# A change to a kernel

A Trainium2 kernel in raw Bass. Each change is traced through the code before it is run; then its result is given, and at the end why.

## The inputs

From the reference program:

~~~python
kernel_name = 'mk_sandwich_d1_jaxref_r4_b998a3'
~~~

The reference program's inputs, by name, type and shape:

~~~text
L0_attn_x: float32 [2, 2048, 256]
L0_attn_in_proj_W: float32 [2048, 256]
L0_attn_in_proj_b: float32 [2048]
L0_attn_conv_w: float32 [512, 4]
L0_attn_conv_b: float32 [512]
L0_attn_dyn_W: float32 [96, 512]
L0_attn_dyn_b: float32 [96]
L0_attn_dt_c: float32 [32]
L0_attn_selB_W: float32 [64, 512]
L0_attn_selC_W: float32 [64, 512]
L0_attn_seldt_W: float32 [32, 512]
L0_attn_beta_W: float32 [32, 512]
L0_attn_beta_b: float32 [32]
L0_attn_rg_W: float32 [32, 512]
L0_attn_rg_b: float32 [32]
L0_attn_ug_W: float32 [32, 512]
L0_attn_ug_b: float32 [32]
L0_attn_Q_W: float32 [1024, 512]
L0_attn_out_W: float32 [256, 512]
L0_attn_D: float32 [512]
L0_attn_rms_w: float32 [256]
L0_attn_gn_w: float32 [512]
L0_attn_gn_b: float32 [512]
L0_ffn_Wr: float32 [256, 8]
L0_ffn_W1: float32 [8, 256, 1024]
L0_ffn_b1: float32 [8, 1024]
L0_ffn_W2: float32 [8, 1024, 256]
L0_ffn_b2: float32 [8, 256]
~~~

## The kernel

This version passes the check below. Parts that the changes do not touch are left out, as marked.

~~~python
from contextlib import ExitStack
import concourse.bass as bass
from concourse import mybir
F32 = mybir.dt.float32
U32 = mybir.dt.uint32
ALU = mybir.AluOpType
ACT = mybir.ActivationFunctionType
AX = mybir.AxisListType
P = 128
B, S, DM, DI, H, HD = 2, 2048, 256, 512, 32, 16
L = S // P
KM, KI = DM // P, DI // P
NCH = S // 512
NSM = 11
E, FF = 8, 1024
FT = FF // P
NV = KI * NCH
NF = NCH * 2 * FT
KR1, KR2, WR = 3, 5, 4
UNITS = [14 + 9 * i // 4 for i in range(L + 1)]
C_CW, C_CB, C_BV, C_BZ, C_D, C_GW, C_GB, C_RMS = 0, 16, 20, 24, 28, 32, 36, 40
NCOL = 42
def build(nc, x, wv, wz, wk, wq, wsm, wo, cols, bk_row, bsm_row, dtc_row, rope, ident_d, group_d,
          wr, w1, b1, w2, b2, out):
    with ExitStack() as ctx:
        def sb(name, shape, dt=F32):
            return ctx.enter_context(nc.sbuf_tensor(name, shape, dt))
        def sem(name):
            return ctx.enter_context(nc.semaphore(name))
        kz = sb("kz", [P, 17408])
        uT = sb("uT", [P, KI * S])
        xnT = sb("xnT", [P, KM, S])
        wshare = sb("wshare", [P, 4608])
        wz_s = sb("wz_s", [P, KM, DI])
        wo_s = sb("wo_s", [P, KI, DM])
        coef = sb("coef", [P, 11 * 512])
        work = sb("work", [P, 7680])
        col = sb("col", [P, NCOL])
        bk_s = sb("bk_s", [1, 2 * DI])
        bsm_s = sb("bsm_s", [P, NSM * H])
        dtc_s = sb("dtc_s", [P, H])
        ident = sb("ident", [P, P])
        group = sb("group", [P, P])
        onerow = sb("onerow", [1, P])
        endf = sb("endf", [P, 12 * H])
        small = sb("small", [P, 576])
        wr_s = sb("wr_s", [P, KM, E])
        idx = sb("idx", [1, 8], U32)
        b2_s = sb("b2_s", [P, 2, DM])
        kap_d = nc.dram_tensor("kap_d", (L, P, 2 * DI), F32).ap()
        x1_d = nc.dram_tensor("x1_d", (P, L, DM), F32).ap()
        ps = ctx.enter_context(nc.psum_tensor("ps", [P, 8, 512], F32))
        def k_ring(slot):
            return kz[:, slot * 1024:(slot + 1) * 1024].rearrange("p (i n) -> p i n", i=2)
        def k1(i):
            return k_ring(i % KR1)
        def k2_slot(j):
            return (0, 2, 1, 3, 4)[j % KR2]
        def k2(j):
            return k_ring(k2_slot(j))
        y_tok = kz[:, 5120:13312].rearrange("p (j n) -> p j n", j=L)
        hid = kz[:, 3072:5120]
        x2T = kz[:, 5120:9216].rearrange("p (k t) -> p k t", k=KM)
        x1_back = kz[:, 5120:9216].rearrange("p (j d) -> p j d", j=L)
        w1_r = [kz[:, 9216 + 1024 * r:9728 + 1024 * r].rearrange("p (k n) -> p k n", k=KM) for r in range(WR)]
        w2_r = [kz[:, 9728 + 1024 * r:10240 + 1024 * r].rearrange("p (f n) -> p f n", f=2) for r in range(WR)]
        r_tok = kz[:, 13312:17408].rearrange("p (j d) -> p j d", j=L)
        VB = 19 * P
        vbuf = [work[:, i * VB:(i + 1) * VB].rearrange("p (j c) -> p j c", c=P) for i in range(2)]
        sall = coef[:].rearrange("p (q j h) -> p q j h", q=NSM, j=L)
        sall_j = coef[:].rearrange("p (q j h) -> p j q h", q=NSM, j=L)
        uT3 = uT[:].rearrange("p (g t) -> p g t", g=KI)
        x_in = uT[:, 0:L * DM].rearrange("p (j d) -> p j d", j=L)
        x_c = uT[:, L * DM:2 * L * DM].rearrange("p (j d) -> p j d", j=L)
        x_re = coef[:, 0:L * DM].rearrange("p (j d) -> p j d", j=L)
        x1_tok = x_re
        wv_s = wshare[:, 0:KM * DI].rearrange("p (k n) -> p k n", k=KM)
        wsm_s = wshare[:, KM * DI:KM * DI + KI * NSM * H].rearrange("p (k n) -> p k n", k=KI)
        wk_s = wshare[:, 2560:4608].rearrange("p (k i n) -> p k i n", k=KM, i=2)
        wq_s = wshare[:, 0:4096].rearrange("p (k i n) -> p k i n", k=KI, i=2)
        cf = coef[:].rearrange("p (q j h) -> p q j h", q=11, j=L)
        G_, H_, RHO, CV, CVS = 0, 4, 8, 9, 10
        PSt = work[:, 0:3072].rearrange("p (a c n) -> p a c n", a=2, c=3)
        tmp = work[:, 3072:7680]
        mt = work[:, 0:3072].rearrange("p (c o g i) -> p c o g i", o=2, g=KI, i=3)
        st6 = small[:, 0:96].rearrange("p (j s) -> p j s", s=6)
        mv = small[:, 96:128].rearrange("p (j s) -> p j s", s=2)
        mean1, rs1 = small[:, 128:144], small[:, 144:160]
        t0, t1, t2 = small[:, 160:176], small[:, 176:192], small[:, 192:208]
        gst6 = small[:, 208:304].rearrange("p (g n s) -> p g n s", g=KI, n=NCH)
        gmv = small[:, 304:312].rearrange("p (g s) -> p g s", s=2)
        gq = small[:, 312:320].rearrange("p (g s) -> p g s", s=2)
        gA, gB, gt = small[:, 320:324], small[:, 324:328], small[:, 328:332]
        gsb = small[:, 332:340].rearrange("p (g s) -> p g s", s=2)
        pool_j = small[:, 340:372].rearrange("p (k j) -> p k j", k=KM)
        pooled = small[:, 372:374]
        lg, mx8, wrow, wbc = small[0:1, 376:384], small[0:1, 384:392], small[0:1, 392:396], small[:, 396:398]
        eps5, eps6 = small[:, 398:399], small[:, 399:400]
        b1_s = small[:, 400:416].rearrange("p (e f) -> p e f", e=2)
        spc = small[:, 416:448]
        sp_t = small[:, 448:480]
        rs2, m2 = small[:, 480:496], small[:, 496:512]
        one_c = small[:, 512:513]
        dd, nb = small[:, 544:560], small[:, 560:576]
        nb1 = mean1
        x_loaded = sem("x_loaded")
        xr_loaded = sem("xr_loaded")
        wa_loaded = sem("wa_loaded")
        wq_loaded = sem("wq_loaded")
        wk_loaded = sem("wk_loaded")
        eb_loaded = sem("eb_loaded")
        w_loaded = [sem(f"w_loaded{r}") for r in range(WR)]
        k_stored = [sem(f"k_stored{r}") for r in range(KR1)]
        k_loaded = [sem(f"k_loaded{r}") for r in range(KR2)]
        x1_ready = sem("x1_ready")
        gn_ready = sem("gn_ready")
        yn_ready = sem("yn_ready")
        xl_ready = sem("xl_ready")
        ln_ready = sem("ln_ready")
        rn_ready = sem("rn_ready")
        fin_ln = sem("fin_ln")
        fn_ready = sem("fn_ready")
        x1_stored = sem("x1_stored")
        x1_loaded = sem("x1_loaded")
        k_ready = sem("k_ready")
        out_stored = sem("out_stored")
        xc_ready = sem("xc_ready")
        xt_ready = sem("xt_ready")
        xt_done = sem("xt_done")
        v_ready = sem("v_ready")
        v_done = sem("v_done")
        conv_done = sem("conv_done")
        u_ready = sem("u_ready")
        sm_ready = sem("sm_ready")
        sm_done = sem("sm_done")
        hd_vec = sem("hd_vec")
        hd_act = sem("hd_act")
        st_vec = sem("st_vec")
        st_act = sem("st_act")
# ... lines 140 to 146 left out
        mt_ready = sem("mt_ready")
        scan_done = sem("scan_done")
        start_ready = sem("start_ready")
        start_used = sem("start_used")
# ... lines 151 to 178 left out
        vec_chain = sem("vec_chain")
        act_chain = sem("act_chain")
        def szb(i):
            return work[:, (i % 2) * 512:(i % 2 + 1) * 512]
        def y2(n):
            return work[:, 2048 + (n % 2) * 2048:2048 + (n % 2 + 1) * 2048].rearrange("p (g t) -> p g t", g=KI)
        def hbuf(i):
            return hid[:, (i % 4) * 512:(i % 4 + 1) * 512]
        def k_stored_count(b, i):
            return 16 * (b * len(range(i % KR1, L - 3, KR1)) + i // KR1 + 1)
        def k_loaded_count(b, j):
            per = len([q for q in range(3, L) if q % KR2 == j % KR2])
            return 16 * (b * per + len([q for q in range(3, j + 1) if q % KR2 == j % KR2]))
        def HS(n):
            return work[:, n * 512:(n + 1) * 512].rearrange("p (j h) -> p j h", j=L)
        block = ctx.enter_context(nc.Block())
        @block.sync
        def _(sp):
            def load(dst, src):
                sp.dma_start(dst, src).then_inc(consts_loaded, 16)
            def load_x(b):
                if b > 0:
                    sp.wait_ge(y2_ready, b * NV)
                sp.dma_start(x_in, x[b].rearrange("(c j) d -> c j d", j=L)).then_inc(x_loaded, 16)
            def load_wa(b):
                if b > 0:
                    sp.wait_ge(kq_ready, b * 2 * L)
                sp.dma_start(wv_s, wv.rearrange("(k p) n -> p k n", p=P)).then_inc(wa_loaded, 16)
                sp.dma_start(wsm_s, wsm.rearrange("(k p) n -> p k n", p=P)).then_inc(wa_loaded, 16)
                sp.dma_start(wk_s, wk.rearrange("(k p) i n -> p k i n", p=P)).then_inc(wk_loaded, 16)
            def load_rope(b):
                if b > 0:
                    sp.wait_ge(kq_used, b * 2 * L)
                sp.dma_start(HS(14), rope[:]).then_inc(rope_loaded, 16)
            def choose_experts(b):
                sp.wait_ge(idx_ready, b + 1)
                chosen = []
                for e in range(2):
                    ex = sp.value_load(idx[0:1, e:e + 1], min_val=0, max_val=E - 1)
                    chosen.append(ex)
                    sp.dma_start(b1_s[:, e], b1[bass.ds(ex, 1)].rearrange("e p f -> p (e f)")
                                 ).then_inc(eb_loaded, 16)
                    sp.dma_start(b2_s[:, e], b2[bass.ds(ex, 1)].to_broadcast([P, DM])).then_inc(eb_loaded, 16)
                return chosen
            def load_pairs(b, chosen, first, last):
                for p in range(first, last):
                    if p >= WR:
                        sp.wait_ge(d_done, b * NF + 2 * (p - WR) + 2)
                    f = 2 * (p % FT)
                    ex, f = chosen[f // FT], f % FT
                    sp.dma_start(w1_r[p % WR], w1[bass.ds(ex, 1)].rearrange("e (k p) n -> p (e k) n", p=P)
                                 [:, :, f * P:(f + 2) * P]).then_inc(w_loaded[p % WR], 16)
                    sp.dma_start(w2_r[p % WR], w2[bass.ds(ex, 1)].rearrange("e (f p) n -> p (e f) n", p=P)
                                 [:, f:f + 2, :]).then_inc(w_loaded[p % WR], 16)
            def pairs_for(units):
                return min(max((units - 1) // 2 + WR, WR), NF // 2)
            load_x(0)
            load(ident[:], ident_d[:])
            load(col[:], cols[:])
            load_wa(0)
            load(bk_s[:], bk_row[:])
            load(bsm_s[:], bsm_row.to_broadcast([P, NSM * H]))
            load(dtc_s[:], dtc_row.to_broadcast([P, H]))
            load(wz_s[:], wz.rearrange("(k p) n -> p k n", p=P))
            load(wo_s[:], wo.rearrange("(k p) n -> p k n", p=P))
# ... lines 244 to 288 left out
        def _(pe):
            mm, tr = nc.tensor.matmul, nc.tensor.transpose
            def normed_x(b):
                for j in range(L):
                    pe.wait_ge(xc_ready, b * L + j + 1)
                    if j >= 2:
                        pe.wait_ge(xt_done, b * L + j - 1)
                    for k in range(KM):
                        t = tr(ps[:, 4 + j % 2, k * P:(k + 1) * P], x_c[:, j, k * P:(k + 1) * P], ident[:])
                    t.then_inc(xt_ready, 1)
            def values(b):
                pe.wait_ge(wa_loaded, b * 32 + 32)
                pe.wait_ge(xt_done, b * L + L)
                for i in range(KI * NCH):
                    g, n = i // NCH, i % NCH
                    if i >= 4:
                        pe.wait_ge(v_done, b * NV + i - 3)
                    for k in range(KM):
                        t = mm(ps[:, i % 4, :], wv_s[:, k, g * P:(g + 1) * P], xnT[:, k, n * 512:(n + 1) * 512],
                               start=(k == 0), stop=(k == KM - 1))
                    t.then_inc(v_ready, 1)
            def head_projections(b):
                pe.wait_ge(u_ready, b * KI + KI)
                for j in range(L):
                    if j >= 2:
                        pe.wait_ge(sm_done, b * L + j - 1)
                    for k in range(KI):
                        t = mm(ps[:, 6 + j % 2, 0:NSM * H], uT3[:, k, j * P:(j + 1) * P], wsm_s[:, k, :],
                               start=(k == 0), stop=(k == KI - 1))
                    t.then_inc(sm_ready, 1)
            def token_u(b, i, j):
                if i >= 2:
                    pe.wait_ge(ut_used, 2 * L * b + i - 1)
                if i == L:
                    pe.wait_ge(mt_ready, b * 2 + 2)
                for g in range(KI):
                    t = tr(ps[:, (2 if i < L else 4) + i % 2, g * P:(g + 1) * P], uT3[:, g, j * P:(j + 1) * P], ident[:])
                t.then_inc(ut_ready, 1)
            def keys(b):
                pe.wait_ge(v_done, b * NV + KI * NCH)
                pe.wait_ge(wk_loaded, b * 16 + 16)
                for i in range(L):
                    j = L - 1 - i
                    token_u(b, i, j)
                    if i >= 1:
                        pe.wait_ge(kq_used, 2 * L * b + i)
                    for c in range(2):
                        o = ps[:, c, :]
                        for k in range(KM):
                            mm(o, xnT[:, k, j * P:(j + 1) * P], wk_s[:, k, c, :], start=(k == 0), stop=False)
                        t = mm(o, onerow[:], bk_s[:, c * DI:(c + 1) * DI], start=False, stop=True)
                    t.then_inc(kq_ready, 1)
                    if b > 0:
                        experts(b - 1, UNITS[i], UNITS[i + 1])
            def turn_ends(b):
                pe.wait_ge(kq_used, 2 * L * b + L)
                pe.wait_ge(ut_used, 2 * L * b + L)
                for o in range(2):
                    pe.wait_ge(end_ready, b * 2 + o + 1)
                    if o:
                        pe.wait_ge(mt_ready, b * 2 + 1)
                    for c in range(3):
                        for g in range(KI):
                            t = tr(ps[:, (3 * o + c) % 4, g * P:(g + 1) * P],
                                   tmp[:, 1536 * o + c * 512 + g * P:1536 * o + c * 512 + (g + 1) * P], ident[:])
                    t.then_inc(end_turned, 1)
            def turn_starts(b):
                pe.wait_ge(scan_done, b + 1)
                hist = tmp[:, 3072:4608].rearrange("p (c g i) -> p i g c", g=KI, i=3)
                for o in range(2):
                    for g in range(KI):
                        t = tr(ps[:, 6 + o, g * P:(g + 1) * P], hist[:, o, g, 0:P], ident[:])
                t.then_inc(start_ready, 1)
            def turn_y(b, j):
                pe.wait_ge(kq_used, 2 * L * b + L + j + 1)
                if j >= 2:
                    pe.wait_ge(yt_done, b * L + j - 1)
                else:
                    pe.wait_ge(start_used, b + 1)
                for g in range(KI):
                    for i in range(2):
                        t = mm(ps[:, 6 + j % 2, g * P:(g + 1) * P], k2(j)[:, i, g * P:(g + 1) * P], ident[:],
                               start=(i == 0), stop=(i == 1))
                t.then_inc(yt_ready, 1)
            def queries(b):
                pe.wait_ge(wq_loaded, b * 16 + 16)
                pe.wait_ge(mt_ready, b * 2 + 2)
                token_u(b, L, 0)
                for j in range(L):
                    if j + 1 < L:
                        token_u(b, L + j + 1, j + 1)
                    if j >= 2:
                        pe.wait_ge(kq_used, 2 * L * b + L + j - 1)
                    for c in range(2):
                        for k in range(KI):
                            t = mm(ps[:, 2 * (j % 2) + c, :], uT3[:, k, j * P:(j + 1) * P], wq_s[:, k, c, :],
                                   start=(k == 0), stop=(k == KI - 1))
                    t.then_inc(kq_ready, 1)
                    if j == 0:
                        turn_starts(b)
                    if j >= 2:
                        turn_y(b, j - 2)
                turn_y(b, L - 2)
                turn_y(b, L - 1)
            def group_sums(b):
                pe.wait_ge(yt_done, b * L + L)
                pe.wait_ge(gq_ready, b + 1)
                mm(ps[:, 6, 0:8], group[:], gq.rearrange("p g s -> p (g s)"),
                   start=True, stop=True).then_inc(gsum_ready, 1)
            def gates_and_output(b):
                pe.wait_ge(kq_used, 2 * L * b + 2 * L)
                pe.wait_ge(ut_used, 2 * L * b + 2 * L)
                def z(n):
                    for g in range(KI):
                        i = n * KI + g
                        if i >= 4:
                            pe.wait_ge(sz_ready, b * NV + i - 3)
                        for k in range(KM):
                            t = mm(ps[:, i % 4, :], wz_s[:, k, g * P:(g + 1) * P],
                                   xnT[:, k, n * 512:(n + 1) * 512], start=(k == 0), stop=(k == KM - 1))
                        t.then_inc(z_ready, 1)
                z(0)
                for n in range(NCH):
                    if n + 1 < NCH:
                        z(n + 1)
                    pe.wait_ge(y2_ready, b * NV + (n + 1) * KI)
# ... lines 415 to 422 left out
            def turn_x2(b):
                for j in range(L):
                    pe.wait_ge(x2_ready, b * L + j + 1)
                    if j >= 2:
                        pe.wait_ge(x2t_done, b * L + j - 1)
                    for k in range(KM):
                        t = tr(ps[:, 6 + j % 2, k * P:(k + 1) * P], r_tok[:, j, k * P:(k + 1) * P], ident[:])
                    t.then_inc(x2t_ready, 1)
            def router(b):
                pe.wait_ge(x2t_done, b * L + L)
                pe.wait_ge(pooled_ready, b + 1)
                for k in range(KM):
                    t = mm(ps[0:1, 6, 0:E], pooled[:, k:k + 1], wr_s[:, k, :], start=(k == 0), stop=(k == KM - 1))
                t.then_inc(logit_ready, 1)
                pe.wait_ge(wrow_ready, b + 1)
                mm(ps[:, 7, 0:2], onerow[:], wrow[:, 0:2], start=True, stop=True).then_inc(wb_ready, 1)
            def experts(b, first, last):
                def up(i):
                    f = i % (2 * FT)
                    p, r, n = i // 2, i // 2 % WR, i // (2 * FT)
                    if i == 0:
                        pe.wait_ge(eb_loaded, b * 64 + 64)
                    pe.wait_ge(w_loaded[r], 32 * (b * (NF // 2 // WR) + p // WR + 1))
                    if i >= 2:
                        pe.wait_ge(h_done, b * NF + i - 1)
                    for k in range(KM):
                        t = mm(ps[:, 4 + i % 2, :], w1_r[r][:, k, (f % 2) * P:(f % 2 + 1) * P],
                               x2T[:, k, n * 512:(n + 1) * 512], start=(k == 0), stop=(k == KM - 1))
                    t.then_inc(h_ready, 1)
                def down(i):
                    f = i % (2 * FT)
                    p, r, n = i // 2, i // 2 % WR, i // (2 * FT)
                    pe.wait_ge(h_done, b * NF + i + 1)
                    pe.wait_ge(w2s_ready, b * (NF // 2) + p + 1)
                    if f == 0 and n > 0:
                        pe.wait_ge(f_used, b * NCH + n)
                    for q in range(4):
                        t = mm(ps[:, 6 + q // 2, (q % 2) * DM:(q % 2 + 1) * DM], hbuf(i)[:, q * P:(q + 1) * P],
                               w2_r[r][:, f % 2, :], start=(f == 0 and q % 2 == 0), stop=(f == 2 * FT - 1),
                               skip_group_check=True)
                    t.then_inc(d_done, 1)
                for i in range(first, last):
                    up(i)
                    if i >= 1:
                        down(i - 1)
                if last == NF:
                    down(NF - 1)
# ... lines 470 to 489 left out
        @block.scalar
        def _(act):
            n_chain = [0]
            af = nc.scalar.activation
            def link(ins):
                n_chain[0] += 1
                ins.then_inc(act_chain, 1)
                act.wait_ge(act_chain, n_chain[0])
            def root(b, k, dst, src, eps):
                act.wait_ge(st_vec, b * 5 + k)
                af(dst, src, ACT.Sqrt, bias=eps).then_inc(st_act, 1)
            def normed_x(b):
                root(b, 1, t1, mv[:, :, 1], eps5)
                root(b, 2, t1, t0, eps6)
                for j in range(L):
                    act.wait_ge(xt_ready, b * L + j + 1)
                    for k in range(KM):
                        t = af(xnT[:, k, j * P:(j + 1) * P], ps[:, 4 + j % 2, k * P:(k + 1) * P], ACT.Copy,
                               scale=col[:, C_RMS + k:C_RMS + k + 1])
                    t.then_inc(xt_done, 1)
            def values_and_u(b):
                for g in range(KI + 1):
                    if g < KI:
                        if g >= 2:
                            act.wait_ge(conv_done, b * KI + g - 1)
                        for n in range(NCH):
                            i = g * NCH + n
                            act.wait_ge(v_ready, b * NV + i + 1)
                            af(vbuf[g % 2][:, 3 + 4 * n:7 + 4 * n, :],
                               ps[:, i % 4, :].rearrange("p (j c) -> p j c", c=P),
                               ACT.Identity, bias=col[:, C_BV + g:C_BV + g + 1]).then_inc(v_done, 1)
                    if g >= 1:
                        act.wait_ge(conv_done, b * KI + g)
                        af(uT3[:, g - 1, :], uT3[:, g - 1, :], ACT.Silu).then_inc(u_ready, 1)
            def heads(b):
                act.wait_ge(hd_vec, b * 5 + 1)
                for t, src in ((HS(0), sall[:, 0]), (HS(1), sall[:, 3]), (sp_t, dtc_s[:])):
                    link(af(t, src, ACT.Abs))
                    link(af(t, t, ACT.Exp, scale=-1.0))
                    af(t, t, ACT.Ln, bias=one_c).then_inc(hd_act, 1)
                af(sall[:, 8:11], sall[:, 8:11], ACT.Sigmoid).then_inc(hd_act, 1)
                act.wait_ge(hd_vec, b * 5 + 2)
                af(HS(4), HS(3), ACT.Abs).then_inc(hd_act, 1)
                act.wait_ge(hd_vec, b * 5 + 3)
                af(HS(9), HS(9), ACT.Ln).then_inc(hd_act, 1)
                act.wait_ge(hd_vec, b * 5 + 4)
                af(HS(9), HS(9), ACT.Tanh, scale=0.5).then_inc(hd_act, 1)
                act.wait_ge(hd_vec, b * 5 + 5)
                af(work[:, 12 * 512:15 * 512], work[:, 9 * 512:12 * 512], ACT.Sqrt).then_inc(hd_act, 1)
            def passes(b):
                act.wait_ge(end_ready, b * 2 + 2)
                for o in range(2):
                    act.wait_ge(end_turned, b * 2 + o + 1)
                    for i in range(3):
                        t = af(mt[:, :, o, :, i].rearrange("p c g -> p g c"),
                               ps[:, (3 * o + i) % 4, :].rearrange("p (g c) -> p g c", g=KI), ACT.Copy)
                    t.then_inc(mt_ready, 1)
                if b > 0:
                    experts(b - 1, UNITS[L], NF)
                    last_root(b - 1)
                    act.wait_ge(out_stored, 16 * b)
                for j in range(L):
                    act.wait_ge(yt_ready, b * L + j + 1)
                    af(y_tok[:, j], ps[:, 6 + j % 2, :], ACT.Copy).then_inc(yt_done, 1)
            def gates_and_norms(b):
                root(b, 3, gt, gt, eps5)
                act.wait_ge(xr_loaded, b * 16 + 16)
                for n in range(NCH):
                    for g in range(KI):
                        i = n * KI + g
                        act.wait_ge(z_ready, b * NV + i + 1)
                        if i >= 2:
                            act.wait_ge(y2_ready, b * NV + i - 1)
                        af(szb(i), ps[:, i % 4, :], ACT.Silu, bias=col[:, C_BZ + g:C_BZ + g + 1]
                           ).then_inc(sz_ready, 1)
                        if i == 0:
                            act.wait_ge(gn_ready, b + 1)
                        yn = y_tok[:, 4 * n:4 * n + 4, g * P:(g + 1) * P]
                        af(yn, yn, ACT.Identity, scale=gA[:, g:g + 1], bias=gB[:, g:g + 1]).then_inc(yn_ready, 1)
                    for j in range(4 * n, 4 * n + 4):
                        af(r_tok[:, j], x_re[:, j], ACT.Identity, scale=rs1[:, j:j + 1], bias=nb1[:, j:j + 1]
                           ).then_inc(xl_ready, 1)
                root(b, 4, t1, mv[:, :, 1], eps5)
                act.wait_ge(ln_ready, b * 2 + 1)
                for j in range(L):
                    af(r_tok[:, j], r_tok[:, j], ACT.Identity, scale=rs2[:, j:j + 1], bias=nb[:, j:j + 1]
                       ).then_inc(rn_ready, 1)
                root(b, 5, t1, mv[:, :, 1], eps5)
                act.wait_ge(ln_ready, b * 2 + 2)
                for j in range(L + 2):
                    if j < L:
                        af(r_tok[:, j], x1_tok[:, j], ACT.Identity, scale=rs2[:, j:j + 1], bias=nb[:, j:j + 1]
                           ).then_inc(x2_ready, 1)
                    if j >= 2:
                        act.wait_ge(x2t_ready, b * L + j - 1)
                        for k in range(KM):
                            t = af(x2T[:, k, (j - 2) * P:(j - 1) * P], ps[:, 6 + j % 2, k * P:(k + 1) * P], ACT.Identity,
                                   accum_out=pool_j[:, k, j - 2:j - 1])
                        t.then_inc(x2t_done, 1)
            def router(b):
                act.wait_ge(idx_ready, b + 1)
                af(wrow[:, 2:3], wrow[:, 3:4], ACT.Exp).then_inc(st_act, 1)
            def experts(b, first, last):
                def evict(n):
                    act.wait_ge(d_done, b * NF + (n + 1) * 2 * FT)
                    for q in range(2):
                        t = af(r_tok[:, 4 * n + 2 * q:4 * n + 2 * q + 2, :],
                               ps[:, 6 + q, :].rearrange("p (j d) -> p j d", j=2), ACT.Copy)
                    t.then_inc(f_used, 1)
                for i in range(first, last):
                    f = i % (2 * FT)
                    p, r, n = i // 2, i // 2 % WR, i // (2 * FT)
                    if i == 0:
                        act.wait_ge(eb_loaded, b * 64 + 64)
                        act.wait_ge(wbc_ready, b + 1)
                    if i % 2 == 0:
                        act.wait_ge(w_loaded[r], 32 * (b * (NF // 2 // WR) + p // WR + 1))
                        af(w2_r[r], w2_r[r], ACT.Copy, scale=wbc[:, f // FT:f // FT + 1]).then_inc(w2s_ready, 1)
                    act.wait_ge(h_ready, b * NF + i + 1)
                    if i >= 4:
                        act.wait_ge(d_done, b * NF + i - 3)
                    af(hbuf(i), ps[:, 4 + i % 2, :], ACT.Gelu, bias=b1_s[:, f // FT, f % FT:f % FT + 1]
                       ).then_inc(h_done, 1)
                    if f == 0 and n > 0:
                        evict(n - 1)
                if last == NF:
                    evict(NCH - 1)
            def last_root(b):
                act.wait_ge(fin_vec, b + 1)
                af(t1, mv[:, :, 1], ACT.Sqrt, bias=eps5).then_inc(fin_act, 1)
                act.wait_ge(fin_ln, b + 1)
                for j in range(L):
                    af(r_tok[:, j], r_tok[:, j], ACT.Identity, scale=rs2[:, j:j + 1], bias=nb[:, j:j + 1]
                       ).then_inc(fn_ready, 1)
            act.wait_ge(consts_loaded, 16 * 9)
# ... lines 625 to 637 left out
        def _(dve):
            n_chain = [0]
            v = nc.vector
            def link(ins):
                n_chain[0] += 1
                ins.then_inc(vec_chain, 1)
                dve.wait_ge(vec_chain, n_chain[0])
            tt, tsc = v.tensor_tensor, v.tensor_scalar
            def stt(o, a, s1, c, op0, op1):
                return v.scalar_tensor_tensor(out=o, in0=a, scalar=s1, in1=c, op0=op0, op1=op1)
            MUL, ADD, SUB, MAX = ALU.mult, ALU.add, ALU.subtract, ALU.max
            def after(n):
                dve.wait_ge(vec_chain, n)
            def mark(ins):
                n_chain[0] += 1
                ins.then_inc(vec_chain, 1)
                return n_chain[0]
            def stats(j, src):
                return mark(v.bn_stats(st6[:, j, :], src))
            def moments(seen):
                mean, var = mv[:, :, 0], mv[:, :, 1]
                after(seen)
                a = mark(tt(mean, st6[:, :, 1], st6[:, :, 4], ADD))
                d = mark(tt(dd, st6[:, :, 1], st6[:, :, 4], SUB))
                q = mark(tt(var, st6[:, :, 2], st6[:, :, 5], ADD))
                after(d)
                d = mark(stt(dd, dd, 0.25, dd, MUL, MUL))
                after(a)
                mark(tsc(mean, mean, 0.5, None, MUL))
                after(d)
                return stt(var, var, 1.0 / DM, dd, MUL, ADD)
            def inverse_std(b, k, seen):
                moments(seen).then_inc(st_vec, 1)
                dve.wait_ge(st_vec, b * 5 + k)
                dve.wait_ge(st_act, b * 6 + k)
                link(v.reciprocal(rs2, t1))
                stt(nb, mv[:, :, 0], -1.0, rs2, MUL, MUL).then_inc(ln_ready, 1)
            def normed_x(b):
# ... lines 676 to 685 left out
                dve.wait_ge(st_act, b * 6 + 2)
                link(v.reciprocal(t2, t1))
                link(tt(t2, t2, rs1, MUL))
                for j in range(L):
                    tsc(x_c[:, j, :], x_in[:, j, :], mv[:, j, 0:1], t2[:, j:j + 1], SUB, MUL).then_inc(xc_ready, 1)
                link(stt(nb1, mv[:, :, 0], -1.0, rs1, MUL, MUL))
            def convolution(b):
                for g in range(KI):
                    dve.wait_ge(v_done, b * NV + (g + 1) * NCH)
                    V, acc = vbuf[g % 2], uT3[:, g, :].rearrange("p (j c) -> p j c", c=P)
                    link(v.memset(V[:, 0:3, 0:1], 0.0))
                    link(v.tensor_copy(V[:, 0:3, 1:P], V[:, L:L + 3, 0:P - 1]))
                    w = lambda k: col[:, C_CW + 4 * g + k:C_CW + 4 * g + k + 1]
                    link(tsc(acc, V[:, 3:19, :], w(3), col[:, C_CB + g:C_CB + g + 1], MUL, ADD))
                    for k in (2, 1):
                        link(stt(acc, V[:, k:k + L, :], w(k), acc, MUL, ADD))
                    stt(acc, V[:, 0:L, :], w(0), acc, MUL, ADD).then_inc(conv_done, 1)
                    dve.wait_ge(conv_done, b * KI + g + 1)
            def heads(b):
# ... lines 705 to 723 left out
                link(v.reciprocal(HS(5), HS(5)))
                link(tt(HS(5), HS(5), spc.unsqueeze(1).to_broadcast([P, L, H]), MUL))
                link(tt(HS(5), HS(5), HS(1), ADD))
                link(stt(HS(6), HS(5), 0.5, HS(0), MUL, MUL))
# ... lines 728 to 771 left out
                link(tt(HS(1), HS(1), HS(5), MUL))
                link(v.tensor_copy(work[:, 3072:3584 + 512].rearrange("p (q j h) -> p q j h", q=2, j=L)[:, :, 0], work[:, 0:1024].rearrange("p (q j h) -> p q j h", q=2, j=L)[:, :, 0]))
                for j in range(1, L):
                    o = work[:, 3072:4096].rearrange("p (q j h) -> p q j h", q=2, j=L)
                    prod = work[:, 1024:1088].rearrange("p (q h) -> p q h", q=2)
                    link(tt(prod, o[:, :, j - 1], HS(0)[:, j:j + 1].to_broadcast([P, 2, H]), MUL))
                    link(tt(HS(3)[:, 0], o[:, 1, j - 1], HS(1)[:, j], MUL))
                    link(tt(HS(3)[:, 1], o[:, 0, j - 1], HS(1)[:, j], MUL))
                    link(tt(o[:, 0, j], prod[:, 0], HS(3)[:, 0], SUB))
                    link(tt(o[:, 1, j], prod[:, 1], HS(3)[:, 1], ADD))
                C, Sn = HS(6), HS(7)
                link(v.memset(HS(8)[:, L - 1], 1.0))
# ... lines 784 to 802 left out
                for c in range(2):
                    link(tt(ef[:, :, c], ef[:, :, 2], HS(5)[:, 0:1].to_broadcast([P, 4, H]), MUL))
            def by_head(ap, n):
                return ap.rearrange("p i (h d) -> p i h d", h=H) if n else ap.rearrange("p (h d) -> p h d", h=H)
            def wide(ap):
                return ap.unsqueeze(len(ap.shape)).to_broadcast([*ap.shape, HD])
            def pass_1(b):
                X = tmp[:, 0:2048].rearrange("p (a i n) -> p a i n", a=2, i=2)
                g = tmp[:, 2048:3072].rearrange("p (a n) -> p a n", a=2)
                Z = tmp[:, 3072:4096].rearrange("p (a n) -> p a n", a=2)
                vs = [tmp[:, 4096:4608], wshare[:, 2048:2560]]
                R = wshare[:, 0:2048].rearrange("p (a i n) -> p a i n", a=2, i=2)
                at = {}
                def rotate(i, a):
                    if i >= 1:
                        dve.wait_ge(k_ready, b * L + i)
                    K = by_head(ps[:, 0:2, :], 1)
                    if a == 0:
                        dve.wait_ge(kq_ready, 2 * L * b + i + 1)
                        at["r0"] = mark(tt(by_head(R[:, 0], 1), K, wide(cf[:, G_:G_ + 2, L - 1 - i]), MUL))
                    else:
                        tt(by_head(R[:, 1], 1), K, wide(cf[:, G_ + 2:G_ + 4, L - 1 - i]), MUL).then_inc(kq_used, 1)
                def rotated(i):
                    after(at["r0"])
                    dve.wait_ge(kq_used, 2 * L * b + i + 1)
                    if i >= KR1:
                        dve.wait_ge(k_stored[i % KR1], k_stored_count(b, i - KR1))
                    tt(k1(i), R[:, :, 0], R[:, :, 1], ADD).then_inc(k_ready, 1)
                def value(i):
                    dve.wait_ge(ut_ready, 2 * L * b + i + 1)
                    if i >= 2:
                        after(at["z"])
                    tt(by_head(vs[i % 2], 0), by_head(ps[:, 2 + i % 2, :], 0), wide(cf[:, CVS, L - 1 - i]), MUL).then_inc(ut_used, 1)
                def summed():
                    after(at["z"])
                    at["sum"] = mark(tt(PSt[:, :, 2], PSt[:, :, 2], Z, ADD))
                rotate(0, 0)
                rotate(0, 1)
                value(0)
                rotated(0)
                rotate(1, 0)
                k = k1(0)
                dve.wait_ge(k_ready, b * L + 1)
                at["x"] = mark(tt(X, k.unsqueeze(2).to_broadcast([P, 2, 2, DI]),
                                  k.unsqueeze(1).to_broadcast([P, 2, 2, DI]), MUL))
                rotate(1, 1)
                value(1)
                after(at["x"])
                mark(tsc(PSt[:, 0, 0], X[:, 0, 0], -1.0, 1.0, MUL, ADD))
                mark(tsc(PSt[:, 1, 1], X[:, 1, 1], -1.0, 1.0, MUL, ADD))
                mark(tsc(PSt[:, 0, 1], X[:, 0, 1], -1.0, None, MUL))
                at["p"] = mark(tsc(PSt[:, 1, 0], X[:, 1, 0], -1.0, None, MUL))
                dve.wait_ge(ut_used, 2 * L * b + 1)
                at["z"] = at["sum"] = mark(tt(PSt[:, :, 2], k, vs[0].unsqueeze(1).to_broadcast([P, 2, DI]), MUL))
                rotated(1)
                for i in range(1, L):
                    k = k1(i)
                    kb = k.unsqueeze(1).to_broadcast([P, 2, 2, DI])
                    more = i + 1 < L
                    after(at["p"])
                    dve.wait_ge(k_ready, b * L + i + 1)
                    at["x"] = mark(tt(X, PSt[:, :, 0:2], kb, MUL))
                    if i >= 2:
                        summed()
                    if more:
                        rotate(i + 1, 0)
                    after(at["x"])
                    at["g"] = mark(tt(g, X[:, :, 0], X[:, :, 1], ADD))
                    if more:
                        rotate(i + 1, 1)
                    after(at["g"])
                    at["x"] = mark(tt(X, g.unsqueeze(2).to_broadcast([P, 2, 2, DI]), kb, MUL))
                    if more:
                        rotated(i + 1)
                    after(at["x"])
                    at["p"] = mark(tt(PSt[:, :, 0:2], PSt[:, :, 0:2], X, SUB))
                    if more:
                        value(i + 1)
                    dve.wait_ge(ut_used, 2 * L * b + i + 1)
                    after(at["sum"])
                    at["z"] = mark(tt(Z, g, vs[i % 2].unsqueeze(1).to_broadcast([P, 2, DI]), MUL))
                summed()
                after(at["sum"])
            def chunk_scan(b):
                ef = endf[:].rearrange("p (o a c h) -> p o a c h", o=2, a=2, c=3)
                for o in range(2):
                    X = tmp[:, o * 1536:o * 1536 + 3072].rearrange("p (a c n) -> p a c n", a=2, c=3)
                    for a in range(2):
                        link(tt(by_head(X[:, a], 1), by_head(PSt[:, a], 1), wide(ef[:, o, a]), MUL))
                    tt(X[:, 0], X[:, 0], X[:, 1], ADD).then_inc(end_ready, 1)
                    dve.wait_ge(end_ready, b * 2 + o + 1)
                hist = tmp[:, 3072:4608].rearrange("p (c g i) -> p c g i", g=KI, i=3)
                prod = small[:, 520:544].rearrange("p (o g i) -> p o g i", o=2, g=KI)
                link(v.memset(hist, 1.0))
                link(v.memset(hist[:, 0, :, 0:2], 0.0))
                dve.wait_ge(mt_ready, b * 2 + 2)
                for c in range(P - 1):
                    link(tt(prod, mt[:, c], hist[:, c].unsqueeze(1).to_broadcast([P, 2, KI, 3]), MUL))
                    link(v.tensor_reduce(hist[:, c + 1, :, 0:2].rearrange("p g o -> p o g"), prod, AX.X, ADD))
                v.tensor_copy(hist[:, 0, :, 2], hist[:, 1, :, 2]).then_inc(scan_done, 1)
                dve.wait_ge(scan_done, b + 1)
            def pass_2(b):
                st = work[:, 0:1024].rearrange("p (i n) -> p i n", i=2)
                sr = work[:, 1024:2048].rearrange("p (i n) -> p i n", i=2)
                Y = tmp[:, 0:1024].rearrange("p (i n) -> p i n", i=2)
                e, vh = tmp[:, 1024:1536], tmp[:, 1536:2048]
                X = tmp[:, 2048:4096].rearrange("p (a i n) -> p a i n", a=2, i=2)
                at = {}
                def value(j):
                    dve.wait_ge(ut_ready, 2 * L * b + L + j + 1)
                    if j >= 1:
                        after(at["e"])
                    tt(by_head(vh, 0), by_head(ps[:, 4 + j % 2, :], 0), wide(cf[:, CV, j]), MUL).then_inc(ut_used, 1)
                def turn(j, i):
                    after(at["st"])
                    at["o"] = mark(tt(by_head(X[:, i], 1), by_head(st, 1), wide(cf[:, H_ + 2 * i:H_ + 2 * i + 2, j]), MUL))
                def turned(j):
                    after(at["o"])
                    at["o"] = mark(tt(X[:, :, 0], X[:, :, 0], X[:, :, 1], ADD))
                def query(j):
                    after(at["o"])
                    dve.wait_ge(kq_ready, 2 * L * b + L + j + 1)
                    tt(k2(j), X[:, :, 0], ps[:, 2 * (j % 2):2 * (j % 2) + 2, :], MUL).then_inc(kq_used, 1)
                dve.wait_ge(start_ready, b + 1)
                v.tensor_copy(st, ps[:, 6:8, :]).then_inc(start_used, 1)
                value(0)
                dve.wait_ge(start_used, b + 1)
                at["st"] = n_chain[0]
                for j in range(L):
                    k = k2(j)
                    after(at["st"])
                    if j >= 3:
                        dve.wait_ge(k_loaded[j % KR2], k_loaded_count(b, j))
                    mark(tt(by_head(sr[:, 0], 0), by_head(st[:, 0], 0), wide(cf[:, RHO, j]), MUL))
                    at["sr"] = mark(tt(by_head(sr[:, 1], 0), by_head(st[:, 1], 0), wide(cf[:, RHO, j]), MUL))
                    if j >= 1:
                        turn(j - 1, 0)
                    after(at["sr"])
                    at["y"] = mark(tt(Y, k, sr, MUL))
                    if j >= 1:
                        turn(j - 1, 1)
                    after(at["y"])
                    at["e"] = mark(tt(e, Y[:, 0], Y[:, 1], ADD))
                    if j >= 1:
                        turned(j - 1)
                    after(at["e"])
                    dve.wait_ge(ut_used, 2 * L * b + L + j + 1)
                    at["e"] = mark(tt(e, vh, e, SUB))
                    if j >= 1:
                        query(j - 1)
                    after(at["e"])
                    at["y"] = mark(tt(Y, k, e.unsqueeze(1).to_broadcast([P, 2, DI]), MUL))
                    after(at["y"])
                    at["st"] = mark(tt(st, sr, Y, ADD))
                    if j + 1 < L:
# ... lines 958 to 966 left out
            def group_stats(b, n):
                dve.wait_ge(yt_done, b * L + 4 * n + 4)
                for g in range(KI):
                    link(v.bn_stats(gst6[:, g, n, :], y_tok[:, 4 * n:4 * n + 4, g * P:(g + 1) * P]))
# ... lines 971 to 987 left out
            def residual(b, n):
                for j in range(4 * n, 4 * n + 4):
                    dve.wait_ge(xl_ready, b * L + j + 1)
                    dve.wait_ge(o_ready, b * L + j + 1)
                    tt(r_tok[:, j], r_tok[:, j], ps[:, 4 + j % 2, 0:DM], ADD).then_inc(o_used, 1)
                    if j > 0:
                        dve.wait_ge(o_used, b * L + j)
                        seen = stats(j - 1, r_tok[:, j - 1])
                if n == NCH - 1:
                    dve.wait_ge(o_used, b * L + L)
                    seen = stats(L - 1, r_tok[:, L - 1])
                return seen
            def gates_and_norms(b):
                def gated(i):
                    return work[:, 1024 + (i % 2) * 512:1536 + (i % 2) * 512]
                def gate(i):
                    n, g = i // KI, i % KI
                    dve.wait_ge(yn_ready, b * NV + i + 1)
                    if i >= 2:
                        dve.wait_ge(y2_ready, b * NV + i - 1)
                    return mark(tt(gated(i).rearrange("p (j c) -> p j c", c=P),
                                   y_tok[:, 4 * n:4 * n + 4, g * P:(g + 1) * P],
                                   szb(i).rearrange("p (j c) -> p j c", c=P), MUL))
                def skip(i):
                    n, g = i // KI, i % KI
                    stt(y2(n)[:, g, :], uT3[:, g, n * 512:(n + 1) * 512], col[:, C_D + g:C_D + g + 1], gated(i), MUL, ADD).then_inc(y2_ready, 1)
                for n in range(NCH):
                    if n >= 2:
                        dve.wait_ge(o_ready, b * L + 4 * (n - 1))
                    for g in range(KI):
                        t = gate(KI * n + g)
                        if g > 0:
                            after(t - 1)
                            skip(KI * n + g - 1)
                    after(t)
                    skip(KI * n + KI - 1)
                    if n >= 1:
# ... lines 1025 to 1034 left out
            def router(b):
                dve.wait_ge(x2t_done, b * L + L)
                link(v.tensor_reduce(pooled, pool_j, AX.X, ADD))
                tsc(pooled, pooled, 1.0 / S, None, MUL).then_inc(pooled_ready, 1)
                dve.wait_ge(pooled_ready, b + 1)
# ... lines 1040 to 1053 left out
            def expert_norm(b):
# ... lines 1055 to 1059 left out
                for j in range(L):
                    dve.wait_ge(f_used, b * NCH + j // 4 + 1)
                    t = mark(tt(r_tok[:, j], r_tok[:, j], b2c, ADD))
                    if j > 0:
                        after(t - (2 if j > 1 else 1))
                        stats(j - 1, r_tok[:, j - 1])
                after(t)
                moments(stats(L - 1, r_tok[:, L - 1])).then_inc(fin_vec, 1)
                dve.wait_ge(fin_vec, b + 1)
# ... lines 1069 to 1097 left out
def program(nc, arrays):
    def dram(name, a):
        return nc.dram_tensor(f"in_{name}", a.shape, F32, kind="ExternalInput").ap()
    args = {name: dram(name, a) for name, a in arrays.items()}
    out = nc.dram_tensor("out", (B, S, DM), F32, kind="ExternalOutput").ap()
    build(nc, **args, out=out)
# ... lines 1104 to 1109 left out
    def by_component(w):
        return np.moveaxis(w.reshape(-1, 2, w.shape[-1]), 1, 0)
    def tiles(v):
        return v.reshape(-1, P).T
# ... lines 1114 to 1139 left out
~~~

## The check

Each version is built for the chip and then run in the instruction-level simulator with its race detector on. The run must end, and the outputs must be finite and agree with the reference within bounds. A version can fail by a data race, a semaphore race, a deadlock, NaN or inf, wrong values, a read of memory that it has not written, or a refusal by the build. The simulator fills memory that was never written with NaN and refuses most reads of bytes that still belong to an earlier tile. The race detector takes semaphore waits and drains, with what follows from them, as order. Queue order serves between TensorE's matmuls and transposes, except in the row-tile case below; on another engine it does not order a compute instruction's write after an earlier compute instruction's read, whatever the distance. It also counts as data races, when nothing orders them, two engines on one PSUM bank and 32-partition quadrant, reads included; two matmuls from different row tiles of one tiling mode into one bank and quadrant; and two Pool instructions in which different Q7 cores both read or both write the same 16 partitions, the cores being counted from each operand's start partition. A wait on an engine's compute instruction covers its earlier compute instructions. Most reads of SBUF or PSUM bytes last written under another tensor's name are refused, padding included.

## Change 1, to the kernel above

~~~diff
--- before.py
+++ after.py
@@ -82,7 +82,11 @@
         G_, H_, RHO, CV, CVS = 0, 4, 8, 9, 10
         PSt = work[:, 0:3072].rearrange("p (a c n) -> p a c n", a=2, c=3)
         tmp = work[:, 3072:7680]
-        mt = work[:, 0:3072].rearrange("p (c o g i) -> p c o g i", o=2, g=KI, i=3)
+        NB, NS = 16, P // 16
+        mt = work[:, 0:3072].rearrange("p (o i m) -> p o i m", o=2, i=3)
+        mts = work[:, 0:3072].rearrange("p (o i q s) -> p o i q s", o=2, i=3, s=NS)
+        starts = tmp[:, 3072:4096].rearrange("p (o m) -> p o m", o=2)
+        firsts = tmp[:, 4096:4288].rearrange("p (m q) -> p m q", m=3)
         st6 = small[:, 0:96].rearrange("p (j s) -> p j s", s=6)
         mv = small[:, 96:128].rearrange("p (j s) -> p j s", s=2)
         mean1, rs1 = small[:, 128:144], small[:, 144:160]
@@ -354,10 +358,9 @@
                     t.then_inc(end_turned, 1)
             def turn_starts(b):
                 pe.wait_ge(scan_done, b + 1)
-                hist = tmp[:, 3072:4608].rearrange("p (c g i) -> p i g c", g=KI, i=3)
                 for o in range(2):
                     for g in range(KI):
-                        t = tr(ps[:, 6 + o, g * P:(g + 1) * P], hist[:, o, g, 0:P], ident[:])
+                        t = tr(ps[:, 6 + o, g * P:(g + 1) * P], starts[:, o, g * P:(g + 1) * P], ident[:])
                 t.then_inc(start_ready, 1)
             def turn_y(b, j):
                 pe.wait_ge(kq_used, 2 * L * b + L + j + 1)
@@ -541,8 +544,7 @@
                 for o in range(2):
                     act.wait_ge(end_turned, b * 2 + o + 1)
                     for i in range(3):
-                        t = af(mt[:, :, o, :, i].rearrange("p c g -> p g c"),
-                               ps[:, (3 * o + i) % 4, :].rearrange("p (g c) -> p g c", g=KI), ACT.Copy)
+                        t = af(mt[:, o, i], ps[:, (3 * o + i) % 4, :], ACT.Copy)
                     t.then_inc(mt_ready, 1)
                 if b > 0:
                     experts(b - 1, UNITS[L], NF)
@@ -891,15 +893,43 @@
                         link(tt(by_head(X[:, a], 1), by_head(PSt[:, a], 1), wide(ef[:, o, a]), MUL))
                     tt(X[:, 0], X[:, 0], X[:, 1], ADD).then_inc(end_ready, 1)
                     dve.wait_ge(end_ready, b * 2 + o + 1)
-                hist = tmp[:, 3072:4608].rearrange("p (c g i) -> p c g i", g=KI, i=3)
-                prod = small[:, 520:544].rearrange("p (o g i) -> p o g i", o=2, g=KI)
-                link(v.memset(hist, 1.0))
-                link(v.memset(hist[:, 0, :, 0:2], 0.0))
+                M = mts
+                blocks = KI * NB
+                prod = [tmp[:, 384 * m:384 * (m + 1)].rearrange("p (o i q) -> p o i q", o=2, i=3) for m in range(2)]
+                part = tmp[:, 768:896].rearrange("p (o q) -> p o q", o=2)
+                link(v.memset(firsts[:, 2], 1.0))
+                f4 = firsts.rearrange("p m (g k) -> p g k m", g=KI)
+                m4 = M[:, :, :, :, NS - 1].rearrange("p o i (g k) -> p o g k i", g=KI)
+                mark(v.memset(f4[:, :, 0, 0:2], 0.0))
                 dve.wait_ge(mt_ready, b * 2 + 2)
-                for c in range(P - 1):
-                    link(tt(prod, mt[:, c], hist[:, c].unsqueeze(1).to_broadcast([P, 2, KI, 3]), MUL))
-                    link(v.tensor_reduce(hist[:, c + 1, :, 0:2].rearrange("p g o -> p o g"), prod, AX.X, ADD))
-                v.tensor_copy(hist[:, 0, :, 2], hist[:, 1, :, 2]).then_inc(scan_done, 1)
+                done = n_chain[0]
+                for s in range(1, NS):
+                    after(done)
+                    for m in range(2):
+                        p = mark(tt(prod[m], M[:, :, m, :, s].unsqueeze(2).to_broadcast([P, 2, 3, blocks]),
+                                    M[:, m, :, :, s - 1].unsqueeze(1).to_broadcast([P, 2, 3, blocks]), MUL))
+                    after(p - 1)
+                    mark(tt(part, prod[0][:, :, 2], M[:, :, 2, :, s], ADD))
+                    after(p)
+                    mark(tt(M[:, :, 0:2, :, s], prod[0][:, :, 0:2], prod[1][:, :, 0:2], ADD))
+                    after(p + 1)
+                    done = mark(tt(M[:, :, 2, :, s], part, prod[1][:, :, 2], ADD))
+                small_p = small[:, 520:544].rearrange("p (o g i) -> p o g i", o=2, g=KI)
+                for k in range(NB - 1):
+                    after(n_chain[0])
+                    link(tt(small_p, m4[:, :, :, k], f4[:, :, k].unsqueeze(1).to_broadcast([P, 2, KI, 3]), MUL))
+                    mark(v.tensor_reduce(f4[:, :, k + 1, 0:2].rearrange("p g o -> p o g"), small_p, AX.X, ADD))
+                after(n_chain[0])
+                s4 = starts.rearrange("p o (q s) -> p o q s", s=NS)
+                apart = [tmp[:, 896 * m:896 * (m + 1)].rearrange("p (o q s) -> p o q s", o=2, s=NS - 1) for m in range(2)]
+                for m in range(2):
+                    t = mark(tt(apart[m], M[:, :, m, :, 0:NS - 1],
+                                firsts[:, m].unsqueeze(1).unsqueeze(3).to_broadcast([P, 2, blocks, NS - 1]), MUL))
+                after(t - 1)
+                mark(tt(apart[0], apart[0], M[:, :, 2, :, 0:NS - 1], ADD))
+                mark(v.tensor_copy(s4[:, :, :, 0], firsts[:, 0:2]))
+                after(t + 1)
+                tt(s4[:, :, :, 1:NS], apart[0], apart[1], ADD).then_inc(scan_done, 1)
                 dve.wait_ge(scan_done, b + 1)
             def pass_2(b):
                 st = work[:, 0:1024].rearrange("p (i n) -> p i n", i=2)
~~~

### Trace

1. The diff, hunk by hunk.
 - Views: `mt` becomes (o i m) over work[0:3072]. `mts` covers the same bytes as (o i q s) with s=8. `starts` is tmp[3072:4096] and `firsts` is tmp[4096:4288].
 - PE `turn_starts`: transposes read `starts[:, o, g*P:(g+1)*P]` into banks 6 and 7.
 - ACT `passes`: three contiguous copies per o go into `mt[:, o, i]`; `mt_ready` is unchanged.
 - DVE `chunk_scan`: the 127-step serial scan becomes 7 in-block steps, 15 block steps and a final application. It uses tmp[0:1792], small[520:544], `vec_chain` and `scan_done`.

2. Sizes. NB=16, NS=8, blocks=4*16=64. `mts` has 2*3*64*8=3072 columns. `firsts` has 3*64=192. `prod` has 2*3*64=384 each, giving tmp[0:768]. `part` has 128, giving tmp[768:896]. `apart` has 2*64*7=896 each, giving tmp[0:1792]. `tmp` is 4608 wide, so everything is inside, and no allocation grows.

3. Index mapping. The PE puts chunk c of group g at bank column g*128+c, and the ACT copy keeps that as m. Then q=m//8=g*16+c//8 and s=c%8. `m4` splits q as (g k), so `m4[:, :, :, k]` is the s=7 matrix of block k in every group, shape [P,2,4,3]. The two sides agree.

4. In-block algebra. The old rule is state[c+1][o] = sum over i of mt[c][o][i]*state[c][i], with state 2 equal to 1. The composition needs M_s[o][0]*M_{s-1}[0][i] + M_s[o][1]*M_{s-1}[1][i], plus M_s[o][2] when i=2. `prod[m]` multiplies `M[:, :, m, :, s]` by `M[:, m, :, :, s-1]`, which is term m. Columns 0:2 get the sum of both products, and column 2 gets `part` (prod[0] plus M_s[o][2]) plus prod[1]. At s=1, 4 and 7 the s-1 operand is already a prefix, so s=7 ends as the full block product.

5. Does the in-place update overtake a read?
 - Let p be the number of the second product. `after(p - 1)` frees prod[0] for `part`, which is p+1.
 - `after(p)` precedes the write of M[:, :, 0:2, :, s], so both products have finished reading columns 0 and 1 of slot s. `part` may still be reading, but it reads column 2 of M and of prod[0], neither of which is written.
 - `after(p + 1)` precedes the write of column 2, so `part` is complete and its read of column 2 is over. That write, p+3, touches columns disjoint from p+2.
 - The next s begins with `after(done)`, done=p+3, which covers the overwriting of both `prod` buffers and the reads of slot s. The Trainium skill (VectorE page) warns that the DRAIN after every DVE op does not make a same-engine read-after-write safe; here each such pair has a wait on `vec_chain`.

6. Block steps. `firsts[:, 2]` is set to 1.0 with a link. `f4[:, :, 0, 0:2]` is zeroed with a mark that is included in `done`, so the first `after(done)` covers it. For k=0, `after(n_chain[0])` covers the last M write, `small_p` is linked, and the reduce writes f4 at k=1. For k=7, the `after` at the top waits for the reduce that wrote f4 at 7, which had also read `small_p`. For k=14, the reduce writes k=15. All 64 entries of components 0 and 1 are therefore written: 4 at k=0 and 60 by reduces. Component 2 comes from the memset. No NaN source is left.

7. Final application. A chunk at s≥1 starts from prefix s-1 applied to its block's first state, and `M[..., 0:NS - 1]` lines up with `s4[..., 1:NS]`. A chunk at s=0 takes `firsts[:, 0:2]`. With t the second product, `after(t - 1)` covers apart[0] before its in-place add (t+1). `after(t + 1)` covers that add and apart[1] before the last add. The copy at t+2 writes only s=0 and the last add only s=1..7, so they need no order between them. Both products overlap old `prod` and `part` bytes, whose last reader is covered by the `after(n_chain[0])` following the k loop.

8. Could the PE read `starts` before the copy lands? `scan_done` sits on the instruction after the copy. By the check's rule, a wait on a compute instruction covers that engine's earlier compute instructions, so `pe.wait_ge(scan_done, b + 1)` covers both.

9. Overlap with the end transposes. They read tmp[0:1536] for o=0 and tmp[1536:3072] for o=1. The memsets that precede the mt wait touch only tmp[4096:4288]. Those bytes were X[:,1] of o=1, whose DVE reader is closed by `dve.wait_ge(end_ready, b * 2 + o + 1)`. `prod`, at tmp[0:768], is written after `dve.wait_ge(mt_ready, b * 2 + 2)`. ACT gives that count only after `end_turned` reaches b*2+2, so the PE reads are finished.

10. ACT writes over PSt. `mt` overlays PSt as before. `act.wait_ge(end_ready, b * 2 + 2)` stands before the first copy, and by then DVE has consumed PSt for both o. DVE's first read of `mts` follows mt_ready b*2+2, and ACT does not write it again in that pass. Bank reuse in `turn_ends` keeps its own mt_ready wait.

11. After the scan. `pass_2` puts X over tmp[2048:4096], which includes `starts`. It first waits `start_ready`, raised by the last transpose that reads `starts`. `st`, at work[0:1024], overwrites M only after `scan_done`. `firsts` lies at work[7168:7360], inside HS(14), which the rope load rewrites for the next batch. `load_rope` waits `kq_used` at b*2*L, raised by DVE after the previous batch's scan.

12. Operand legality. The widest patterns have partition plus three free dims, for instance (1536,2),(0,3),(8,64) and (0,2),(1,64),(0,7). The earlier `tt(X, k.unsqueeze(2)...)` has the same rank. Reduce input is [P,2,4,3] and output [P,2,4]. Everything on DVE here is fp32 SBUF starting at partition 0, so no different-quadrant inputs arise. ACT reads one 512-column bank.

13. Do values drift? Matrix prefixes are formed before being applied, which only reassociates fp32 sums. The homogeneous 1 in component 2 is handled in step 4. At most 7 compositions per block and 15 block steps leave rounding of ordinary size if the chunk matrices stay bounded. Parts of `heads` that set the end factors are left out, so that bound is not proven from printed lines.

14. Weighing. No fault was found. The riskiest access is the in-place write of `M[:, :, 0:2, :, s]` while products read the same slot, closed by `after(p)`; next is `part` against the column 2 write, closed by `after(p + 1)`. The forecast is that the version passes, with a small remainder for numerical tolerance.

Verdict before the run: it passes the check (chance of passing: 92 in 100).

### Result

The version passed the check. It also gave the right result on a Trainium2 chip.

## Why change 1 passed

A near version failed with a data race:

~~~text
RaceCondition: Single-core race (core 0)
READ(work) without proper synchronization with prior op WRITE(work) which is DVE instruction #417, but this READ is only synchronized with DVE instructions through #416.
Prior Instruction I-6035 : DVE TensorTensor wait:S[vec_chain]>=321 out=[dt.float32@work_set+3840:[[7680, 128], [1, 64]]] in=[dt.float32@work_set+3200:[[7680, 128], [1, 64]], dt.float32@work_set+1025:[[7680, 128], [8, 64]]] op=AluOpType.add  update:S[vec_chain]++1
[cut]
~~~

From that version to this one (the hunks that bear on the fault; 2 others are left out):

~~~diff
--- before.py
+++ after.py
@@ -906,16 +906,13 @@
                 for s in range(1, NS):
                     after(done)
-                    for o in range(2):
-                        p = mark(tt(prod[o], M[:, o, 0:2, :, s].unsqueeze(2).to_broadcast([P, 2, 3, blocks]),
-                                    M[:, :, :, :, s - 1], MUL))
-                    for o in range(2):
-                        after(p - 1 + o)
-                        a = mark(tt(part[:, o], prod[o][:, 0, 2], M[:, o, 2, :, s], ADD))
-                        if o == 0:
-                            a0 = a
-                    for o in range(2):
-                        done = mark(tt(M[:, o, 0:2, :, s], prod[o][:, 0, 0:2], prod[o][:, 1, 0:2], ADD))
-                    for o in range(2):
-                        done = mark(tt(M[:, o, 2, :, s], part[:, o], prod[o][:, 1, 2], ADD))
+                    for m in range(2):
+                        p = mark(tt(prod[m], M[:, :, m, :, s].unsqueeze(2).to_broadcast([P, 2, 3, blocks]),
+                                    M[:, m, :, :, s - 1].unsqueeze(1).to_broadcast([P, 2, 3, blocks]), MUL))
+                    after(p - 1)
+                    mark(tt(part, prod[0][:, :, 2], M[:, :, 2, :, s], ADD))
+                    after(p)
+                    mark(tt(M[:, :, 0:2, :, s], prod[0][:, :, 0:2], prod[1][:, :, 0:2], ADD))
+                    after(p + 1)
+                    done = mark(tt(M[:, :, 2, :, s], part, prod[1][:, :, 2], ADD))
                 small_p = small[:, 520:544].rearrange("p (o g i) -> p o g i", o=2, g=KI)
                 for k in range(NB - 1):
~~~

The tightest place is the in-place composition inside a block. `part` is written by one DVE add and read by the add that writes `M[:, :, 2, :, s]`. `after(p + 1)` waits for exactly that write, which carries mark p+1. `after(p)` guards the reads of columns 0 and 1 and of both products before `M[:, :, 0:2, :, s]` is overwritten. `after(done)` closes the step.

The near version shows what `after(p + 1)` prevents. Its message names the write at work+3840, which is tmp+768, `part[:, 0]`. Its inputs are 3200 (`prod[0][:, 0, 2]`) and 1025 (`M[:, 0, 2, :, 1]`), so s=1. It waits for 321, which is p-1, so p is 322 and this write is 323. The last wait there, `after(p - 1 + o)` with o=1, stops at 322, and no `after` stands before the adds that read `part[:, o]`. The message agrees: synchronized through #416, write is #417. The reader is not printed; it is likely the o=0 add into `M[:, o, 2, :, s]`.

The rule, from the check and the message, is that a DVE read needs a wait reaching the writer, or an explicit drain after it. The Trainium skill's VectorE page measures stale reads between consecutive operations, and none after one intervening operation. Here three intervene, so harm on the chip is unclear; that version's chip behaviour is not run.

The trace in hindsight. The forecast was right. Step 5 decided it: "`after(p + 1)` precedes the write of column 2, so `part` is complete", the wait that the near version lacked. Step 7 does the same for `apart`, with t, t+1 and t+2 recounted correctly. One sentence of step 7 is false: only `apart[0]`, at tmp[0:896], overlaps the old `prod` and `part` bytes, while `apart[1]`, at tmp[896:1792], overlaps neither; the wait named there covers `apart[0]`, so the forecast is not affected. The sizes 3072, 192, 384 and 896, the 4 plus 60 entries of step 6, and the overlap of `firsts` at work[7168:7360] with HS(14) all recount. Step 13 rested on the left-out part of `heads` and left the rounding bound open; the passing check and the right result on the chip settle it for these inputs.

To carry over. When a serial scan on the Vector engine is split into marked operations with counted waits, number each mark and check that the wait before every read reaches the mark of the write that produced it, scratch such as `part` included, even when unrelated operations stand between.
